# A change to a kernel

A Trainium2 kernel in raw Bass. Each change is traced through the code before it is run; then its result is given, and at the end why.

## The inputs

From the reference program:

~~~python
kernel_name = 'mk_hybrid_d1_jaxref_r4_0a09bd'
~~~

The reference program's inputs, by name, type and shape:

~~~text
L0_attn_a_sequence: float32 [1, 4096, 256]
L0_attn_a_A: float32 [256, 16]
L0_attn_a_W_B: float32 [16, 256]
L0_attn_a_b_B: float32 [16]
L0_attn_a_W_C: float32 [16, 256]
L0_attn_a_b_C: float32 [16]
L0_attn_a_W_Delta: float32 [1, 256]
L0_attn_a_b_Delta: float32 [1]
L0_attn_a_bias_Delta: float32 [1]
L0_attn_b_Wq: float32 [256, 256]
L0_attn_b_bq: float32 [256]
L0_attn_b_Wk: float32 [256, 256]
L0_attn_b_bk: float32 [256]
L0_attn_b_Wv: float32 [256, 256]
L0_attn_b_bv: float32 [256]
L0_attn_b_Wo: float32 [256, 256]
L0_attn_b_bo: float32 [256]
L0_ffn_theta: float32 [256, 256]
L0_ffn_phi: float32 [256, 256]
L0_ffn_theta_noise: float32 [256, 256]
L0_ffn_phi_noise: float32 [256, 256]
~~~

## The kernel

This version passes the check below. Parts that the changes do not touch are left out, as marked.

~~~python
from contextlib import ExitStack
import numpy as np
import concourse.bass as bass
from concourse import mybir
F32 = mybir.dt.float32
BF16 = mybir.dt.bfloat16
ACT = mybir.ActivationFunctionType
ALU = mybir.AluOpType
AXX = mybir.AxisListType.X
P = 128
S = 4096
D = 256
DH = D // P
NT = S // P
TPC = 4
CH = TPC * P
NC = S // CH
NS = 16
CPT = P // NS
NJ = D // CPT
NJH = NJ // DH
SC = 1024
NSC = S // SC
WBUF = 6
NT_SCAN = NJ * NSC
BY_DVE = (0, 3, 6)
TPS = SC // P
H = 16
DK = D // H
EPS = 1e-5
NPART = 3
Q_SLOTS = (0, 0, 1, 1, 0, 2)
K_SLOTS = (0, 1, 0, 1, 2, 0)
Q_TWIN, K_TWIN = Q_SLOTS[:4], K_SLOTS[:4]
LANE = DK * len(Q_TWIN)
KR = DK * len(Q_SLOTS)
KM = KR + NPART
SCALE = 0.25
QH = S // 2
QC = QH // CH
NKT = S // P
QB = S // 4
NB = 4 * H
BS = NKT // 2
STEPS = 4 * BS
# ... lines 46 to 53 stand in the diff
TURN_AT = 7
SLOTS = MAXU + 1
TWO_PI = 2 * np.pi
C1, C2 = 6.28125, float(np.float32(TWO_PI - 6.28125))
C3 = TWO_PI - C1 - C2
ROUND = 1.5 * 2 ** 23
PI_IN = 3.1415925
class Chain:
    def __init__(self, eng, done, base=0):
        self.eng, self.done, self.base, self.n = eng, done, base, 0
    def link(self, ins):
        ins.then_inc(self.done, 1)
        self.n += 1
        self.eng.wait_ge(self.done, self.base + self.n)
class Mem:
    pass
KB = 256
ARENA = 168
def place(mem, kb, shape, dt=F32):
    words = int(np.prod(shape)) * (2 if dt == BF16 else 4) // 4
    flat = mem.arena[:, kb * KB:kb * KB + words]
    if dt == BF16:
        flat = flat.bitcast(BF16)
    names = "abcd"[:len(shape)]
    if len(shape) == 1:
        return flat
    return flat.rearrange(f"p ({' '.join(names)}) -> p {' '.join(names)}", **dict(zip(names, shape)))
def make_sems(nc, ctx, stage, names):
    return [ctx.enter_context(nc.semaphore(f"{stage}_{n}")) for n in names.split()]
def later(n):
    return not isinstance(n, int) or n > 0
def ends_apart(eng, n, body):
    body(0, True, False)
    for i in range(1, n - 1):
        body(i, False, False)
    body(n - 1, False, True)
def norm_and_project(nc, mem, io, ctx):
    def sb(name, shape, dt):
        return ctx.enter_context(nc.sbuf_tensor(name, shape, dt))
    w_bcd = place(mem, 160, [DH, 3, P])
    bias = sb("bias_bcd", [P, 4], F32)
    recip_a = sb("recip_a", [P, NJ], F32)
    mask = sb("channel_mask", [P, CPT], F32)
# ... lines 97 to 101 left out
    tp = mem.banks[:, 6:8, :]
    pb = mem.banks[:, 0:6, :].rearrange("p (i n) t -> p i n t", i=2)
    (loaded, consts, pool_step, gather_step, sums_done, stats_done, std_ready, rstd_ready, xn_ready, t_ready, xnt_ready,
     proj_ready, proj_read, neg_ready, exp_ready, ln_ready, bias_ready,
     soft_added, angles_loaded, angle_step, table_step) = make_sems(
        nc, ctx, "np", "loaded consts poolstep gatherstep sums stats std rstd xn t xnt proj projread neg "
        "exp ln bias softadded anglesloaded anglestep tablestep")
    x_loaded = make_sems(nc, ctx, "np", " ".join(f"x{i}" for i in range(NC)))
    mem.norm = Mem()
    mem.norm.loaded, mem.norm.consts, mem.norm.gather_step, mem.norm.angle_step = loaded, consts, gather_step, angle_step
    mem.norm.proj_read, mem.norm.neg_ready, mem.norm.soft_added = proj_read, neg_ready, soft_added
    def tiles(i):
        return slice(i * TPC, (i + 1) * TPC)
    def cols(i):
        return slice(i * CH, (i + 1) * CH)
# ... lines 117 to 135 left out
    mem.norm.minus_abs, mem.norm.outputs, mem.norm.project = minus_abs, outputs, project
# ... lines 137 to 241 left out
    def scalar(act):
# ... lines 243 to 246 left out
        def copy_turned(i):
            act.wait_ge(t_ready, i + 1)
            nc.scalar.activation(mem.x_t[:, :, cols(i)], tp, ACT.Copy).then_inc(xnt_ready, 1)
# ... lines 250 to 298 left out
UT = 2
NU_F = NT // UT
EARLY_U = NU_F // 2
EARLY_T = EARLY_U * UT
class FfnUnits:
    def __init__(self, nc, mem, ctx, stage, xn, xnt, sq, amp, tp, ri):
        def sb(name, shape):
            return ctx.enter_context(nc.sbuf_tensor(f"{stage}_{name}", shape, F32))
        self.nc, self.mem = nc, mem
# ... lines 308 to 313 left out
        (self.std_ready, self.rstd_ready, self.shift_ready, self.xn_ready, self.t_ready, self.xnt_ready, self.ri_ready,
         self.sq_ready, self.sum_ready, self.amp_ready, self.x_ready, self.stats_done, self.sums_done) = make_sems(
            nc, ctx, stage, "std rstd shift xn t xnt ri sq sum amp x stats sums")
# ... lines 317 to 332 left out
    def act_copy_turned(self, act, u):
# ... lines 334 to 336 left out
        self.nc.scalar.activation(self.xnt(u), self.tp(u), ACT.Copy).then_inc(self.xnt_ready, 1)
# ... lines 338 to 451 left out
def load_early(mem, sp, step):
    now, keys = slice(0, QB), slice(0, QH)
    for n in range(len(Q_TWIN)):
# ... lines 455 to 464 left out
        if step == 3:
            blocks = rows_of(mem, 1, K_TWIN[n], 0, keys).rearrange("r s (b o t) -> (r s) b o t", o=2, t=CH)
# ... lines 467 to 482 left out
def scan_to_projection(nc, mem, io, ctx):
# ... lines 484 to 488 left out
    decay = mem.banks[:, 0:4, :].rearrange("p (a b) t -> p a (b t)", a=2)
    xr = mem.banks[:, 4:6, :].rearrange("p b t -> p (b t)")
    yb = mem.banks[:, 6:8, :].rearrange("p b t -> p (b t)")
# ... lines 492 to 502 left out
    units = FfnUnits(nc, mem, ctx, "f1", xn=lambda u: place(mem, u % 2 * 2, [UT, D]),
# ... lines 504 to 506 left out
                     tp=lambda u: xr[:, u % 2 * CH:(u % 2 + 1) * CH].rearrange("p (h t) -> p h t", h=DH),
# ... lines 508 to 520 left out
    xnt = place(mem, 28, [2, DH, CH])
    parts = place(mem, 36, [NU, NPART, CH], BF16)
    cross = place(mem, 112, [NU, CH])
    roped = place(mem, 120, [NU, CH])
    rest = place(mem, 128, [NU, CH])
    tp = yb.rearrange("p (h t) -> p h t", h=DH)
    vb = xr.rearrange("p (k d) -> p k d", k=TPC)
    qb = decay.rearrange("p a (b t) -> p (a b) t", t=CH)
# ... lines 529 to 532 left out
    mem.parts_stored, mem.values_read, mem.pairs_read = stored, v_read, roped_ready
    def chunk(i):
        return slice(i * CH, (i + 1) * CH)
# ... lines 536 to 563 left out
    def tensor(pe):
        def spread_x(n):
# ... lines 566 to 568 left out
            for b in range(SC // CH):
                last = nc.tensor.matmul(
                    x_bank(n)[:, b * CH:(b + 1) * CH], mem.spread[:, j % NJH, :],
                    mem.x_t[:, j // NJH, c * SC + b * CH:c * SC + (b + 1) * CH], start=True, stop=True)
# ... lines 573 to 600 left out
        def sum_pair(one, two, b):
# ... lines 602 to 605 left out
            for n in (one, two):
                g, r = channels(n) % NJH // 4, channels(n) % 4
                last = nc.tensor.matmul(
                    yb[32 * g:32 * g + 32, b * CH:(b + 1) * CH], mem.gather[:, channels(n), :],
                    hc(n)[:, b * CH:(b + 1) * CH], start=(r == 0), stop=(r == 3), tile_position=(0, 32 * g))
# ... lines 611 to 621 left out
        units.pe_turn(pe, 0)
        pe.wait_ge(scan_done, NT_SCAN - 1)
        units.pe_products(pe, 0)
        scan_tile(NT_SCAN - 1)
        sum_pair(NT_SCAN - 2, NT_SCAN - 1, 1)
        pe.wait_ge(scan_done, NT_SCAN)
        units.pe_products(pe, 1)
        turn_y(NSC * DH)
        for u in range(2, NU_F - 1):
            units.pe_products(pe, u)
            if u == EARLY_U + 1:
                out_bias()
        def turn(i):
            if i < 2:
                pe.wait_ge(xn_by_dve, i + 1)
            else:
                pe.wait_ge(xn_by_act, i - 1)
            if i > 0:
                pe.wait_ge(xnt_ready, i)
            for h in range(DH):
                for k in range(TPC):
                    last = nc.tensor.transpose(tp[:, h, k * P:(k + 1) * P], xn[:, i % 2, k, h * P:(h + 1) * P],
                                               mem.ident[:])
            last.then_inc(t_ready, 1)
        def values(i):
            if i > 0:
                pe.wait_ge(v_read, i)
            for k in range(TPC):
                for h in range(DH):
                    last = nc.tensor.matmul(vb[:, k, :], xnt[:, i % 2, h, k * P:(k + 1) * P], w_v[:, h, :],
                                            start=(h == 0), stop=(h == DH - 1))
            last.then_inc(v_ready, 1)
        def half_pairs(i, n):
            if i > 0:
                pe.wait_ge(roped_ready, (i - 1) * NU + n + 1)
            for h in range(DH):
                last = nc.tensor.matmul(qb[:, n, :], w_qk[:, n // 2, h, n % 2 * P:(n % 2 + 1) * P],
                                        xnt[:, i % 2, h, :], start=(h == 0), stop=(h == DH - 1))
            last.then_inc(qk_ready, 1)
        pe.wait_ge(bias_added, 1)
        turn(0)
        units.pe_products(pe, NU_F - 1)
        pe.wait_ge(weights_loaded, 48)
# ... lines 665 to 671 stand in the diff
            half_pairs(i, 1)
            if i + 1 < NC:
# ... lines 674 to 679 stand in the diff
            if k >= 2:
                act.wait_ge(y_turned, k - 1)
            nc.scalar.activation(ysb, yb, ACT.Copy).then_inc(y_copied, 1)
        def late_exps():
            for q in range(LATE, NSC):
                act.wait_ge(mem.norm.neg_ready, q + 1)
                nc.scalar.activation(mem.soft[:, q, :], mem.soft[:, q, :], ACT.Exp).then_inc(exp_ready, 1)
        def late_logs():
            for q in range(LATE, NSC):
                act.wait_ge(exp_ready, q - LATE + 1)
                nc.scalar.activation(mem.soft[:, q, :], mem.soft[:, q, :], ACT.Ln, bias=1.0).then_inc(ln_ready, 1)
        def soft_here(n):
            if n // NJ < LATE and n % NJ < 4:
                act.wait_ge(mem.norm.soft_added, n // NJ + 1)
            if n // NJ >= LATE and n % NJ < 4:
                act.wait_ge(soft_added, n // NJ - LATE + 1)
        def decay_less_one(n):
            if not by_pool(n):
                return
            m, j = pool_before(n), channels(n)
            soft_here(n)
            if m >= 2:
                act.wait_ge(u_pool, m - 1)
            nc.scalar.activation(less[:, m % 2, :], mem.delta[:, cols(n)], ACT.Exp,
                                 scale=mem.a_scale[:, j:j + 1]).then_inc(early_decay, 1)
            act.wait_ge(early_decay, m + 1)
            nc.scalar.activation(less[:, m % 2, :], less[:, m % 2, :], ACT.Copy, bias=-1.0).then_inc(less_ready, 1)
        def save_carry(n):
            act.wait_ge(scan_done, n + 1)
            nc.scalar.activation(mem.carry[:, channels(n):channels(n) + 1], st[:, n % 2, SC - 1:SC],
                                 ACT.Copy).then_inc(carry_saved, 1)
        for n in range(NT_SCAN):
            if n >= 2:
                act.wait_ge(scan_done, n - 1)
            if n < 2:
                act.wait_ge(mem.norm.proj_read, NC - 1 + n)
            soft_here(n)
            nc.scalar.activation(decay[:, n % 2, :], mem.delta[:, cols(n)], ACT.Exp,
                                 scale=mem.a_scale[:, channels(n):channels(n) + 1]).then_inc(decay_ready, 1)
            if n >= 2 and n - 2 + NJ < NT_SCAN:
                save_carry(n - 2)
            if n % NJH == 3 and n > NJH:
                copy_y(n // NJH)
# ... lines 723 to 732 left out
                act.wait_ge(mem.norm.angle_step, 10)
                nc.scalar.activation(mem.w_ffn[:], mem.w_ffn[:], ACT.Sin)
        nc.scalar.activation(std[:, 0, :], mem.eps[:], ACT.Sqrt).then_inc(table_ready, 1)
        act.wait_ge(table_ready, 1)
        def normalise(i):
            act.wait_ge(next_shift, 1 if (i + 1) * TPC <= EARLY_T else 2)
            act.wait_ge(t_ready, i - 1)
            for k in range(TPC):
                t = i * TPC + k
                last = nc.scalar.activation(xn[:, i % 2, k, :], mem.x[:, t, :], ACT.Identity, bias=shift[:, t, :],
                                            scale=mem.rstd[:, t, :])
            last.then_inc(xn_by_act, 1)
        def copy_turned(i):
            act.wait_ge(t_ready, i + 1)
            if i >= 2:
                act.wait_ge(qk_ready, (i - 1) * NU)
            nc.scalar.activation(xnt[:, i % 2], tp, ACT.Copy).then_inc(xnt_ready, 1)
        def copy_v(i):
            act.wait_ge(v_ready, i + 1)
            nc.scalar.activation(mem.v[:, i * TPC:(i + 1) * TPC, :], vb, ACT.Copy).then_inc(v_read, 1)
        def high(i, n):
            act.wait_ge(roped_ready, i * NU + n + 1)
            if i > 0:
                act.wait_ge(stored[n], i * 16)
            nc.scalar.activation(parts[:, n, 0], roped[:, n], ACT.Copy).then_inc(hi_ready, 1)
        def middle(i, n):
            act.wait_ge(rest_ready, i * NU + n + 1)
            nc.scalar.activation(parts[:, n, 1], rest[:, n], ACT.Copy).then_inc(mid_ready, 1)
        units.act_start(act)
        for u in range(NU_F):
            units.act_unit(act, u)
            if u == 0:
                copy_y(NSC * DH)
            if u == EARLY_U + 2:
                act.wait_ge(next_stats, EARLY_U)
                nc.scalar.activation(std[:, early, :], mem.mv[:, early, 1:2], ACT.Sqrt,
                                     bias=mem.eps[:, 0:1]).then_inc(next_std, 1)
        copy_turned(0)
        units.act_roots(act, NU_F - 1)
        act.wait_ge(next_stats, NU_F)
        nc.scalar.activation(std[:, late, :], mem.mv[:, late, 1:2], ACT.Sqrt,
                             bias=mem.eps[:, 0:1]).then_inc(next_std, 1)
        for i in range(NC):
# ... lines 776 to 782 stand in the diff
            if i + 1 < NC:
                copy_turned(i + 1)
            if i + 2 < NC:
                normalise(i + 2)
            high(i, 0)
            high(i, 1)
# ... lines 789 to 794 stand in the diff
    def vector(dve):
        def add_y(k, tile, half):
            dve.wait_ge(y_turned, k)
            xs = mem.x[:, tile:tile + TPS, half * P:(half + 1) * P]
            nc.vector.tensor_tensor(xs, turned_y, xs, ALU.add).then_inc(x_added, 1)
        def times_b(n):
            dve.wait_ge(xr_ready, n + 1)
            if n % NJ == 0:
                dve.wait_ge(mem.norm.proj_read, 2 * (n // NJ) + 2)
            nc.vector.tensor_tensor(w[:, n % WBUF, :], x_bank(n), mem.b_rep[:, cols(n)], ALU.mult).then_inc(w_done, 1)
        def softplus(q):
            dve.wait_ge(ln_ready, q - LATE + 1)
            z = mem.delta[:, q * SC:(q + 1) * SC]
            nc.vector.scalar_tensor_tensor(z, z, 0.0, mem.soft[:, q, :], ALU.max, ALU.add).then_inc(soft_added, 1)
        def own_u(n):
            dve.wait_ge(w_done, n + 1)
            dve.wait_ge(decay_ready, n + 1)
            nc.vector.scalar_tensor_tensor(w[:, n % WBUF, :], decay[:, n % 2, :], -1.0, w[:, n % WBUF, :], ALU.add,
                                           ALU.mult).then_inc(u_dve, 1)
        times_b(0)
        own_u(0)
        def scan_tile(n):
            j, k = channels(n), n // NJH
            if by_pool(n):
                dve.wait_ge(u_pool, pool_before(n) + 1)
                dve.wait_ge(decay_ready, n + 1)
            else:
                dve.wait_ge(u_dve, n - pool_before(n) + 1)
            if n == 0:
                dve.wait_ge(mem.norm.consts, 3)
            if n >= 2:
                dve.wait_ge(hc_done, n - 1)
            if 2 <= n < NT_SCAN - NJ + 2:
                dve.wait_ge(carry_saved, n - 1)
            elif n >= NT_SCAN - NJ + 2:
                dve.wait_ge(carry_saved, NT_SCAN - NJ)
            nc.vector.tensor_tensor_scan(st[:, n % 2, :], decay[:, n % 2, :], w[:, n % WBUF, :],
                                         mem.carry[:, j:j + 1], ALU.mult, ALU.add).then_inc(scan_done, 1)
            ahead = [m for m in range(1, NT_SCAN) if scan_before(m) == n]
            own = n + 1 < NT_SCAN and not by_pool(n + 1)
            if own and len(ahead) >= 2:
                times_b(ahead.pop(0))
            if own:
# ... lines 838 to 941 left out
                pool.wait_ge(y_done, n - 3)
            nc.gpsimd.tensor_tensor(hc(n), st[:, n % 2, :], mem.c_rep[:, cols(n)],
                                    ALU.mult).then_inc(hc_done, 1)
            if n + 3 < NT_SCAN:
                u(n + 3)
        for u in range(NU_F):
            units.pool_unit(pool, u)
        units.pool_add_amp(pool, NU_F - 1)
        pool.wait_ge(units.x_ready, NU_F)
        nc.gpsimd.memset(mem.k_rows[KR:P, :, :], 1.0).then_inc(ones_ready, 1)
        pool.wait_ge(ones_ready, 1)
        def what_hi_leaves(i, n):
            pool.wait_ge(hi_ready, i * NU + n + 1)
            if i > 0:
                pool.wait_ge(lo_ready, (i - 1) * NU + n + 1)
            nc.gpsimd.tensor_tensor(rest[:, n], roped[:, n], parts[:, n, 0],
                                    ALU.subtract).then_inc(rest_ready, 1)
        def low(i, n):
            pool.wait_ge(mid_ready, i * NU + n + 1)
            nc.gpsimd.tensor_tensor(parts[:, n, 2], rest[:, n], parts[:, n, 1],
                                    ALU.subtract).then_inc(lo_ready, 1)
        for i in range(NC):
            for n in range(0, NU, 2):
                what_hi_leaves(i, n)
                what_hi_leaves(i, n + 1)
                low(i, n)
                low(i, n + 1)
    return sync, tensor, scalar, vector, gpsimd
def attention(nc, mem, io, out, ctx):
    def sb(name, shape, dt):
        return ctx.enter_context(nc.sbuf_tensor(name, shape, dt))
    q_rows_f = place(mem, 100, [DH, QH])
    k_rows, q_rows, q_twin, k_twin = mem.k_rows, mem.q_rows, mem.q_twin, mem.k_twin
    q_twin_f = place(mem, 0, [DH, QH])
    v_ones = place(mem, 116, [2, NKT, VW])
    prob = place(mem, 48, [PBUF, QH])
    acc_sb = place(mem, 124, [2, CH])
    acc_odd = place(mem, 128, [CH])[0:P // 2]
    part_max = place(mem, 99, [2, QT, NC])
    neg_max = sb("neg_max", [P, QT], F32)
    neg_rest = sb("neg_rest", [P, QT], F32)
    neg_parts = sb("neg_parts", [P, NPART, NT], BF16)
# ... lines 984 to 991 stand in the diff
    def behind_prob(i, n, size, pattern, **sizes):
        return left[:, i + n * size:i + (n + 1) * size].rearrange(pattern, **sizes)
    units = FfnUnits(
        nc, mem, ctx, "f2",
        xn=lambda u: behind_prob(0, u % 2, 512, "p (k d) -> p k d", k=UT),
        xnt=lambda u: behind_prob(1024, u % 2, 512, "p (h t) -> p h t", h=DH),
        sq=lambda u: behind_prob(2048, u % 2, 1024, "p (k a d) -> p k a d", k=UT, a=2),
        amp=lambda u: behind_prob(4096, u % 2, 512, "p (k d) -> p k d", k=UT),
        tp=lambda u: banks[:, SB + u % 2, :].rearrange("p (h t) -> p h t", h=DH),
        ri=lambda u: banks[:, 2 + 4 * (u % 2):4 + 4 * (u % 2), :].rearrange("p k (a d) -> p k a d", a=2))
    (bias_added, sums_loaded0, sums_loaded1, recip_ready, recip_stored0, recip_stored1, att_ready, o_ready,
     o_added, out_stored) = make_sems(
        nc, ctx, "ao", "bias sumsloaded0 sumsloaded1 recip recipstored0 recipstored1 att o added stored")
    sums_loaded, recip_stored = (sums_loaded0, sums_loaded1), (recip_stored0, recip_stored1)
    att_loaded = make_sems(nc, ctx, "ao", " ".join(f"att{i}" for i in range(NC)))
    recip_loaded = make_sems(nc, ctx, "ao", " ".join(f"recip{i}" for i in range(4)))
    (first_loaded, rest_loaded, rows_loaded, ones_set, v_ready, first_ready, first_read, even_ready, odd_ready, dve_read,
     low_ready, split_step, neg_ready, turn_ready, max_copied, max_moved, half_low, half_high, s_low, s_high, exp_done,
     pv_done, acc_read, odd_moved, odd_copied, acc_summed) = make_sems(
        nc, ctx, "at", "firstloaded restloaded rowsloaded ones v firstready firstread evenready oddready dveread low "
        "splitstep neg turnready maxcopied maxmoved halflow halfhigh slow shigh exp pv accread oddmoved oddcopied accsummed")
    stored = make_sems(nc, ctx, "at", "stored0 stored1 stored2 stored3")
    LOAD = 16 * 2 * (len(Q_SLOTS) + len(Q_TWIN))
    FIRST_LOAD = 16 * 2 * len(Q_TWIN)
    REST_LOAD = 16 * (2 * len(Q_TWIN) + 2 * (len(Q_SLOTS) - len(Q_TWIN)))
    WIDE = 4
    TURN_STEP = (MAXU + TURN_AT - LEAD) // 4
    def units_done(b, u):
        return (b - 1) * MAXU + u + 1
    def lane_ready(b, u):
        return (b - 1) * (MAXU // 2) + u // 2 + 1
    def position(u):
        return u + (1 if u >= TURN_AT else 0)
    def unit_bank(b, u):
        return (b * SLOTS + position(u)) % MB
# ... lines 1027 to 1033 stand in the diff
                r = base + n * DK
                eng.dma_start(rows[r:r + DK, h % 2, cols],
                              mem.qk_parts[which, part, h * (DK // 2):(h + 1) * (DK // 2), :, cols].rearrange(
                                  "r s t -> (r s) t")).then_inc(done, 16)
    def load_even_blocks(eng, h, done, first=0):
        for n, part in enumerate(K_TWIN):
            r = LANE + n * DK
            blocks = mem.qk_parts[1, part, h * (DK // 2):(h + 1) * (DK // 2), :, :].rearrange(
                "r s (b o t) -> (r s) b o t", o=2, t=CH)
            eng.dma_start(k_twin[r:r + DK, h % 2, first:NC // 2, :], blocks[:, first:NC // 2, 0, :]).then_inc(done, 16)
    def sync(sp):
        def load(h):
            load_rows(sp, q_rows, 0, 0, Q_SLOTS, h, rows_loaded)
            load_rows(sp, k_rows, 0, 1, K_SLOTS, h, rows_loaded)
            load_rows(sp, q_twin, LANE, 0, Q_TWIN, h, rows_loaded)
            load_even_blocks(sp, h, rows_loaded)
        def store(b, last=False):
            h, q = b // 4, b % 4
            if not last:
                sp.wait_ge(acc_read, b + 1)
                sp.dma_start(acc_odd, acc_sb[P // 2:P, b % 2, :]).then_inc(odd_moved, 16)
            sp.wait_ge(acc_summed, b + 1)
            for j in range(2):
                c = 2 * q + j
                sp.dma_start(mem.att_t[h * DK:(h + 1) * DK, c * CH:(c + 1) * CH],
                             acc_sb[32 * j:32 * j + DK, b % 2, :]).then_inc(stored[q], 16)
            r = h * QC + q % 2 * 2
            sp.dma_start(mem.sums[q // 2, r:r + 2, :], acc_sb[DK:DK + 33:32, b % 2, :]).then_inc(stored[q], 16)
# ... lines 1062 to 1076 stand in the diff
            by_chunk = mem.recip[half].rearrange("(d h c) t -> h d c t", d=DH, c=QC)
            for c in range(QC):
                for h in range(H // DH):
                    sp.dma_start(recip_rows[h * DK:(h + 1) * DK, half, c, :, :],
                                 by_chunk[h:h + 1, :, c, :].broadcast_to([DK, DH, CH])
                                 ).then_inc(recip_loaded[half * 2 + c // 2], 16)
        def move_max(b):
            h, q = b // 4, b % 4
            sp.wait_ge(max_copied, b + 1)
            for n in range(NPART):
                sp.dma_start(q_rows[KR + n:KR + n + 1, h % 2, q * QB:(q + 1) * QB]
                             .rearrange("o (t q) -> o t q", q=P),
                             max_rows[n * NT + q * QT:n * NT + (q + 1) * QT, :]).then_inc(max_moved, 16)
        then = slice(QB, S)
        load_even_blocks(sp, 0, first_loaded, NC // 4)
        load_rows(sp, q_rows, 0, 0, Q_TWIN, 0, rest_loaded, cols=then)
        load_rows(sp, q_twin, LANE, 0, Q_TWIN, 0, rest_loaded, cols=then)
        load_rows(sp, q_rows, 0, 0, Q_SLOTS, 0, rest_loaded, skip=len(Q_TWIN))
        move_max(0)
        for b in range(NB - 1):
            h = b // 4
            if b == 0:
                sp.wait_ge(first_ready, 1)
                load(1)
            elif b % 4 == 0 and h < H - 1:
                sp.wait_ge(s_low, h * (3 * STEPS))
                sp.wait_ge(s_high, h * STEPS)
                sp.wait_ge(even_ready, lane_ready(b - 1, MAXU - 2))
                sp.wait_ge(odd_ready, lane_ready(b - 1, MAXU - 1))
                load(h + 1)
            if b > 0:
                store(b - 1)
            move_max(b + 1)
        sp.wait_ge(even_ready, lane_ready(NB - 1, MAXU - 2))
        load_weighed(0)
        store(NB - 2)
        spread_reciprocals(0)
        store(NB - 1, last=True)
        sp.wait_ge(s_low, H * (3 * STEPS))
        sp.wait_ge(s_high, H * STEPS)
        load_weighed(1)
        spread_reciprocals(1)
        ov = out.rearrange("a (t p) d -> (a p) t d", p=P)
# ... lines 1120 to 1127 left out
    def gpsimd(pool):
# ... lines 1129 to 1132 left out
        def copy_v(h):
            nc.gpsimd.tensor_copy(v_ones[:, h % 2, :, 0:DK], mem.v[:, :, h * DK:(h + 1) * DK]).then_inc(v_ready, 1)
# ... lines 1135 to 1151 left out
        copy_v(0)
        copy_v(1)
# ... lines 1154 to 1156 left out
        def add_odd(b):
            if b < NB - 1:
                pool.wait_ge(odd_moved, 16 * (b + 1))
            else:
                pool.wait_ge(odd_copied, 1)
                pool.wait_ge(acc_read, NB)
            even = acc_sb[0:P // 2, b % 2, :]
            nc.gpsimd.tensor_tensor(even, even, acc_odd, ALU.add).then_inc(acc_summed, 1)
        for b in range(NB):
            if b > 0:
                add_odd(b - 1)
            if b > 0 and b % 4 == 0 and b // 4 + 1 < H:
                pool.wait_ge(pv_done, b * BS)
                copy_v(b // 4 + 1)
            if b + 1 < NB:
                split_max(b + 1)
        add_odd(NB - 1)
# ... lines 1174 to 1176 left out
    def tensor(pe):
# ... lines 1178 to 1187 left out
        def max_product(out, h, t, c):
# ... lines 1189 to 1192 left out
            return nc.tensor.matmul(out, q_rows[0:LANE, par, q], k_rows[0:LANE, par, c * CH:(c + 1) * CH],
# ... lines 1194 to 1200 left out
        def turn_max(b):
            if b == NB - 1:
# ... lines 1203 to 1208 left out
        def max_stream(b, u):
            if u == MAXU + TURN_AT and b + 1 < NB:
                turn_max(b + 1)
            b, u = (b + 1, u) if u < MAXU else (b + 2, u - MAXU)
            if b < NB:
                max_unit(b, u)
        def operands(h, t, j, rows):
            kt, c = 2 * (t % BS) + j // 2, 2 * (t // BS) + j % 2
            return (k_rows[rows, h % 2, kt * P:(kt + 1) * P], q_rows[rows, h % 2, c * CH:(c + 1) * CH])
# ... lines 1218 to 1223 left out
        def bank_weighed(h, t, j):
            if t % BS == 0 and j == 0:
                pe.wait_ge(max_moved, (4 * h + t // BS + 1) * 16 * NPART)
# ... lines 1227 to 1247 left out
        def weigh(h, t):
            b, kp = 4 * h + t // BS, t % BS
# ... lines 1250 to 1254 left out
            for j in range(4):
                last = nc.tensor.matmul(acc[32 * j:32 * j + VW, :], v_ones[:, h % 2, 2 * kp + j // 2, :],
                                        prob[:, t % PBUF, j * CH:(j + 1) * CH], start=(kp == 0),
                                        stop=(kp == BS - 1), tile_position=(0, 32 * j))
            last.then_inc(pv_done, 1)
        def out_unit(i):
            half, first = i // (NU_F // 2), i % (NU_F // 2) * UT
            pe.wait_ge(att_ready, half * QC * DH + (first // TPC + 1) * DH)
            if i >= 2:
                pe.wait_ge(o_added, i - 1)
            for k in range(UT):
                for h in range(DH):
                    last = nc.tensor.matmul(sc[:, i % 2, k * D:(k + 1) * D],
                                            att_half[half][:, h, (first + k) * P:(first + k + 1) * P],
                                            mem.w_o[:, h, :], start=(h == 0), stop=(h == DH - 1))
            last.then_inc(o_ready, 1)
        def last_block_step(t, nt):
            if nt is not None:
                for j in range(4):
                    score(H - 1, nt, j)
            weigh(H - 1, t - 1)
        def step(h, t):
            b, u = 4 * h + t // BS, LEAD + 4 * (t % BS)
            nh, nt = (h, t + 1) if t < STEPS - 1 else (h + 1, 0)
            if (h, t) >= (H - 1, STEPS - BS - 1):
                last_block_step(t, nt if nh < H else None)
                return
            max_stream(b, u)
            first_half(nh, nt, 0)
            first_half(nh, nt, 1)
            max_stream(b, u + 1)
            first_half(nh, nt, 2)
            second_half(nh, nt, 0)
            first_half(nh, nt, 3)
            max_stream(b, u + 2)
            second_half(nh, nt, 1)
            second_half(nh, nt, 2)
            second_half(nh, nt, 3)
            max_stream(b, u + 3)
            if t > 0:
                weigh(h, t - 1)
            elif h > 0:
                weigh(h - 1, STEPS - 1)
        pe.wait_ge(mem.early_loaded, EARLY_LOAD)
# ... lines 1299 to 1307 stand in the diff
                pe.wait_ge(first_read, g - 1)
            for i in range(WIDE):
                max_product(wide_banks(g)[:, i, :], 0, t, m * WIDE + i).then_inc(first_ready, 1)
        pe.wait_ge(ones_set, 2)
        pe.wait_ge(rest_loaded, REST_LOAD)
        pe.wait_ge(first_read, MAXU // WIDE)
        for u in range(LEAD):
            if u == TURN_AT:
                turn_max(0)
            max_unit(1, u)
        for j in range(4):
            first_half(0, 0, j)
        for j in range(4):
            second_half(0, 0, j)
        for h in range(H):
            for t in range(STEPS):
                step(h, t)
        weigh(H - 1, STEPS - 1)
# ... lines 1326 to 1331 stand in the diff
            if u >= OUT_LAG and u < NU_F // 2 + OUT_LAG:
                out_unit(NU_F // 2 + u - OUT_LAG)
        units.pe_products_by_tile(pe)
# ... lines 1335 to 1343 stand in the diff
        def copy_turned(b):
            if b > 0:
                act.wait_ge(max_moved, b * (16 * NPART))
            act.wait_ge(turn_ready, b + 1)
            nc.scalar.activation(max_rows[:], turned(b + 1), ACT.Copy).then_inc(max_copied, 1)
        def step(h, t):
            b, kp = 4 * h + t // BS, t % BS
            if h * STEPS + t >= PBUF:
                act.wait_ge(pv_done, h * STEPS + t - PBUF + 1)
            for j in range(4):
                n = 4 * t + j
                if j == 1:
                    act.wait_ge(s_high, h * STEPS + (t + 1))
                else:
                    act.wait_ge(s_low, h * (3 * STEPS) + (3 * t + max(j, 1)))
                nc.scalar.activation(prob[:, t % PBUF, j * CH:(j + 1) * CH], sc[:, n % SB, :], ACT.Exp,
                                     scale=SCALE).then_inc(exp_done, 1)
            if kp == 1 and b > 0:
                copy_block(b - 1)
            if kp == TURN_STEP and b + 1 < NB:
                copy_turned(b + 1)
        for parts in mem.parts_stored:
            act.wait_ge(parts, 16 * NC)
        load_rows(act, k_rows, 0, 1, K_TWIN, 0, first_loaded, cols=slice(QH, S))
        load_rows(act, k_rows, 0, 1, K_SLOTS, 0, rest_loaded, skip=len(K_TWIN))
        copy_turned(0)
        for h in range(H):
            for t in range(STEPS):
                step(h, t)
        copy_block(NB - 1)
        units.act_start(act)
        for u in range(NU_F - 1):
            units.act_unit(act, u)
        units.act_square_tile(act, 0)
        units.act_roots(act, NU_F - 2)
        units.act_root_tile(act, 0)
        units.act_square_tile(act, 1)
        units.act_root_tile(act, 1)
    def vector(dve):
        def max_units(b, first, end):
            for u in range(first, end):
                dve.wait_ge(odd_ready if u % 2 else even_ready, lane_ready(b, u))
                nc.vector.tensor_reduce(part_max[:, b % 2, u // NC, u % NC:u % NC + 1], mx[:, unit_bank(b, u), :],
                                        AXX,
                                        ALU.max).then_inc(dve_read, 1)
        def row_max(b):
            parts = part_max[:, b % 2, :, :] if b > 0 else part_max[:, 0, :, 0:NC // WIDE]
            if b > 0:
                dve.wait_ge(dve_read, units_done(b, MAXU - 1))
                dve.wait_ge(neg_ready, b)
            else:
                dve.wait_ge(first_read, MAXU // WIDE)
            nc.vector.tensor_reduce(neg_max[:], parts, AXX, ALU.max, negate=True).then_inc(low_ready, 1)
        for g in range(MAXU // WIDE):
            dve.wait_ge(first_ready, (g + 1) * WIDE)
            m, t = g // QT, g % QT
            nc.vector.tensor_reduce(part_max[:, 0, t, m:m + 1], wide_banks(g), mybir.AxisListType.XY,
                                    ALU.max).then_inc(first_read, 1)
        row_max(0)
        for b in range(1, NB):
            max_units(b, 0 if b == 1 else 1, MAXU)
            if b + 1 < NB:
                max_units(b + 1, 0, 1)
            row_max(b)
        def reciprocals(half):
            dve.wait_ge(sums_loaded[half], 16)
            nc.vector.reciprocal(recip[:, half, :], sums[:, half, :]).then_inc(recip_ready, 1)
        def weigh_row(r):
            half, c, dh = r // (QC * DH), r // DH % QC, r % DH
            if dh == 0:
                dve.wait_ge(att_loaded[half * QC + c], 16)
                if c % 2 == 0:
                    dve.wait_ge(recip_loaded[half * 2 + c // 2], 16 * 2 * (H // DH))
            att = att_half[half][:, dh, c * CH:(c + 1) * CH]
            nc.vector.tensor_tensor(att, recip_rows[:, half, c, dh, :], att, ALU.mult).then_inc(att_ready, 1)
        def add_out(i):
            dve.wait_ge(bias_added, i // 2 + 1)
            dve.wait_ge(o_ready, i + 1)
            xs = mem.x[:, i * UT:(i + 1) * UT, :]
            nc.vector.tensor_tensor(xs, sc[:, i % 2, :].rearrange("p (k d) -> p k d", k=UT), xs,
                                    ALU.add).then_inc(o_added, 1)
# ... lines 1425 to 1430 stand in the diff
        units.dve_stats(dve, 0)
        add_out(2)
        dve.wait_ge(o_added, 2)
        units.dve_stats(dve, 1)
        add_out(3)
        dve.wait_ge(o_added, 3)
        units.dve_scale(dve, 0)
        units.dve_scale(dve, 1)
        units.dve_stats(dve, 2)
        add_out(4)
        add_out(5)
        reciprocals(1)
        for i in range(6, NU_F // 2):
            add_out(i)
        for u in range(NU_F):
            if u == OUT_LAG:
                for r in range(QC * DH, 2 * QC * DH):
                    weigh_row(r)
            if u + 3 < NU_F:
                dve.wait_ge(o_added, u + 4)
                units.dve_stats(dve, u + 3)
            if u + 2 < NU_F:
                units.dve_scale(dve, u + 2)
            if u >= OUT_LAG and u < NU_F // 2 + OUT_LAG:
                add_out(NU_F // 2 + u - OUT_LAG)
        units.dve_add_squares_tile(dve, 0)
        units.dve_add_amp_tile(dve, 0)
        units.dve_add_squares_tile(dve, 1)
        units.dve_add_amp_tile(dve, 1)
    return sync, tensor, scalar, vector, gpsimd
def hybrid_kernel(nc, io, out):
    with ExitStack() as ctx:
        def sb(name, shape, dt, where=ctx):
            return where.enter_context(nc.sbuf_tensor(name, shape, dt))
        mem = Mem()
        mem.x = sb("x_res", [P, NT, D], F32)
        mem.six = sb("bn_six", [P, NT, 6], F32)
        mem.mv = sb("mean_var", [P, NT, 2], F32)
        mem.rstd = sb("rstd", [P, NT, 1], F32)
        mem.ident = sb("ident", [P, P], F32)
        mem.ident_b = sb("ident_b", [P, P], BF16)
        mem.eps = sb("eps", [P, 1], F32)
        mem.w_ffn = sb("w_ffn", [P, DH, 2 * D], F32)
        mem.a_scale = sb("a_scale", [P, NJ], F32)
        mem.carry = sb("carry", [P, NJ], F32)
        mem.arena = sb("arena", [P, ARENA * KB], F32)
        mem.x_t = place(mem, 0, [DH, S])
        mem.b_rep = place(mem, 48, [S])
        mem.delta = place(mem, 64, [S])
        mem.c_rep = place(mem, 80, [S])
        mem.soft = place(mem, 96, [NSC, SC])
        mem.spread = place(mem, 32, [NJH, P])
        mem.gather = place(mem, 164, [NJ, 32])
        mem.w_o = place(mem, 96, [DH, D])
        mem.b_o = place(mem, 98, [1, D])
        mem.v = place(mem, 136, [NKT, D])
        mem.q_twin = place(mem, 0, [2, S], BF16)
        mem.k_twin = place(mem, 16, [2, NC // 2, CH], BF16)
        mem.k_rows = place(mem, 80, [2, S], BF16)
        mem.q_rows = place(mem, 100, [2, S], BF16)
        mem.early_loaded, = make_sems(nc, ctx, "at", "earlyloaded")
        mem.qk_parts = nc.dram_tensor("qk_parts", [2, NPART, D // 2, 2, S], BF16, kind="Internal").ap()
        mem.att_t = nc.dram_tensor("att_t", [D, S], F32, kind="Internal").ap()
        mem.recip = nc.dram_tensor("att_recip", [2, H * QC, CH], F32, kind="Internal").ap()
        mem.sums = nc.dram_tensor("att_sums", [2, H * QC, CH], F32, kind="Internal").ap()
        mem.banks = ctx.enter_context(nc.psum_tensor("banks", [P, 8, CH], F32))
        first = norm_and_project(nc, mem, io, ctx)
        middle, last = scan_to_projection(nc, mem, io, ctx), attention(nc, mem, io, out, ctx)
        with nc.Block() as block:
            @block.sync
            def _(sp):
# ... lines 1502 to 1519 left out
def rope_tables():
    freq = (1.0 / np.float32(10000.0) ** (np.arange(0, DK, 2, dtype=np.float32) / np.float32(DK))).astype(np.float32)
    ang = (np.arange(S, dtype=np.float32)[None, :] * freq[:, None]).astype(np.float32)
    return np.stack([np.tile(np.cos(ang), (H, 1)), np.tile(np.sin(ang), (H, 1))]).astype(np.float32)
def kernel(**inputs):
# ... lines 1525 to 1527 left out
    halves = lambda w: w.reshape(*w.shape[:-1], H, 2, DK // 2).swapaxes(-3, -2)
# ... lines 1529 to 1554 left out
~~~

## The check

Each version is built for the chip and then run in the instruction-level simulator with its race detector on. The run must end, and the outputs must be finite and agree with the reference within bounds. A version can fail by a data race, a semaphore race, a deadlock, NaN or inf, wrong values, a read of memory that it has not written, or a refusal by the build. The simulator fills memory that was never written with NaN and refuses most reads of bytes that still belong to an earlier tile.

## Change 1, to the kernel above

~~~diff
--- before.py
+++ after.py
@@ -46,8 +46,9 @@
 SB = 4
 MB = 3
 VW = 32
+LATE_V = NC - 1
 PBUF = 4
-OUT_LAG = 2
+OUT_LAG = 4
 QT = QB // P
 MAXU = QT * NC
 LEAD = 19
@@ -665,7 +666,8 @@
         pe.wait_ge(units.xnt_ready, NU_F)
         for i in range(NC):
             pe.wait_ge(xnt_ready, i + 1)
-            values(i)
+            if i < LATE_V:
+                values(i)
             if i == 0:
                 pe.wait_ge(units.sq_ready, NU_F)
             half_pairs(i, 0)
@@ -674,6 +676,8 @@
                 turn(i + 1)
             half_pairs(i, 2)
             half_pairs(i, 3)
+        for i in range(LATE_V, NC):
+            values(i)
     def scalar(act):
         def copy_y(k):
             act.wait_ge(y_done, k * NJH)
@@ -776,7 +780,8 @@
             if i > 0:
                 high(i - 1, 2)
                 high(i - 1, 3)
-            copy_v(i)
+            if i < LATE_V:
+                copy_v(i)
             if i > 0:
                 middle(i - 1, 2)
                 middle(i - 1, 3)
@@ -789,6 +794,7 @@
             middle(i, 0)
             middle(i, 1)
         high(NC - 1, 2)
+        copy_v(NC - 1)
         high(NC - 1, 3)
         middle(NC - 1, 2)
         middle(NC - 1, 3)
@@ -984,8 +990,8 @@
     max_rows = sb("max_rows", [NPART * NT, P], BF16)
     banks = mem.banks
     sc, acc, mx = banks[:, 0:SB, :], banks[:, SB, :], banks[:, SB + 1:SB + 1 + MB, :]
-    sums = place(mem, 24, [2, CH])[0:H * QC]
-    recip = place(mem, 28, [2, CH])[0:H * QC]
+    sums = place(mem, 24, [2, H * QC * CH // P])
+    recip = place(mem, 28, [2, H * QC * CH // P])
     recip_rows = place(mem, 136, [2, QC, DH, CH])
     att_half = (q_twin_f, q_rows_f)
     left = prob.rearrange("p a q -> p (a q)")
@@ -1027,7 +1033,7 @@
     def turned(b):
         return mx[:, (b * SLOTS + TURN_AT) % MB, :].bitcast(BF16)[0:NPART * NT, 0:P]
     def wide_banks(g):
-        return banks[:, (g + 1) % 2 * WIDE:((g + 1) % 2 + 1) * WIDE, :]
+        return banks[:, g % 2 * WIDE:(g % 2 + 1) * WIDE, :]
     def load_rows(eng, rows, base, which, slots, h, done, skip=0, cols=slice(0, S)):
         for n, part in enumerate(slots):
             if n >= skip:
@@ -1062,15 +1068,17 @@
         def load_weighed(half):
             for q in (2 * half, 2 * half + 1):
                 sp.wait_ge(stored[q], 16 * 3 * H)
-            sp.dma_start(sums[:, half, :], mem.sums[half]).then_inc(sums_loaded[half], 16)
+            sp.dma_start(sums[:, half, :], over_partitions(mem.sums[half])).then_inc(sums_loaded[half], 16)
             for c in range(QC):
                 i = half * QC + c
                 sp.dma_start(att_half[half][:, :, c * CH:(c + 1) * CH],
                              mem.att_t[:, i * CH:(i + 1) * CH].rearrange("(h p) t -> p h t", p=P)
                              ).then_inc(att_loaded[i], 16)
+        def over_partitions(rows):
+            return rows.rearrange("r (a t) -> (r a) t", t=H * QC * CH // P)
         def spread_reciprocals(half):
             sp.wait_ge(recip_ready, half + 1)
-            sp.dma_start(mem.recip[half], recip[:, half, :]).then_inc(recip_stored[half], 16)
+            sp.dma_start(over_partitions(mem.recip[half]), recip[:, half, :]).then_inc(recip_stored[half], 16)
             sp.wait_ge(recip_stored[half], 16)
             if half == 0:
                 sp.wait_ge(v_ready, H)
@@ -1299,9 +1307,9 @@
         for g in range(MAXU // WIDE):
             m, t = g // QT, g % QT
             if g == 0:
+                pe.wait_ge(mem.pairs_read, NC * 2 * DH)
+            if g == 1:
                 pe.wait_ge(mem.values_read, NC)
-            if g == 1:
-                pe.wait_ge(mem.pairs_read, NC * 2 * DH)
             if g == QT:
                 pe.wait_ge(first_loaded, FIRST_LOAD)
             if g >= 2:
@@ -1326,6 +1334,7 @@
         for i in range(NU_F // 2):
             out_unit(i)
         pe.wait_ge(acc_read, NB)
+        pe.wait_ge(odd_copied, 1)
         units.pe_turn(pe, 0)
         for u in range(NU_F - 1):
             units.pe_products(pe, u)
@@ -1335,9 +1344,6 @@
     def scalar(act):
         def copy_block(b):
             act.wait_ge(pv_done, (b + 1) * BS)
-            if b == NB - 1:
-                act.wait_ge(acc_summed, NB - 1)
-                nc.scalar.activation(acc_odd, acc[P // 2:P, :], ACT.Copy).then_inc(odd_copied, 1)
             if b >= 2:
                 act.wait_ge(stored[(b - 2) % 4], ((b - 2) // 4 + 1) * (16 * 3))
             nc.scalar.activation(acc_sb[:, b % 2, :], acc[:], ACT.Copy).then_inc(acc_read, 1)
@@ -1425,6 +1431,11 @@
         reciprocals(0)
         for r in range(QC * DH):
             weigh_row(r)
+        def copy_odd_sums():
+            dve.wait_ge(pv_done, NB * BS)
+            dve.wait_ge(acc_summed, NB - 1)
+            nc.vector.tensor_copy(acc_odd, acc[P // 2:P, :]).then_inc(odd_copied, 1)
+        copy_odd_sums()
         add_out(0)
         add_out(1)
         dve.wait_ge(o_added, 1)
~~~

### Trace

1. Hunks in order.
   - Constants: `LATE_V = NC - 1` = 7; `OUT_LAG` 2 to 4.
   - PE projection: `values(7)` moves behind all `half_pairs`; touches banks 4-5, `v_ready`, `xnt`.
   - ACT projection: `copy_v(7)` moves behind `high(7, 2)`; touches `v_read`.
   - `sums` and `recip` become [128, 2, 256] at KB 24 and 28.
   - `wide_banks(g)`: even g on banks 0-3, odd g on banks 4-7.
   - SP: `over_partitions` reshapes `mem.sums` and `mem.recip`.
   - PE attention: the waits on `pairs_read` and `values_read` swap between g = 0 and 1.
   - PE tail: a new wait on `odd_copied`.
   - ACT `copy_block`: the `acc_odd` copy and its `acc_summed` wait are removed.
   - DVE: `copy_odd_sums` added, reading `acc` (bank 4), writing `acc_odd`, incrementing `odd_copied`.

2. Can the late `values(7)` deadlock? PE at i = 7 issues `half_pairs(7, 0..3)`, the last waiting for `roped_ready` >= 6*4+4 = 28, then `values(7)` waits for `v_read` >= 7, met by `copy_v(6)`. ACT's `high(7, 2)` needs `roped_ready` 31, from pairs PE has already issued; then `copy_v(7)` needs `v_ready` 8. For i = 0 and i = 3 the order is the old one. No cycle appears.

3. Are its operands still intact? `xnt[:, 1]` would next be written by `copy_turned(9)`, which does not exist. `xnt` spans KB 28-36; the early row buffers sit at 0-24, 80-96 and 100-116. The place of `w_v` and the waits before the calls of `load_early` are left out, so nothing further is concluded there.

4. Wide groups: g = 0 writes banks 0-3, where `qb` lived. `pe.wait_ge(mem.pairs_read, NC * 2 * DH)` is 32 = NC*NU, every release of `qb`. g = 1 writes banks 4-7: `vb` in 4-5 is released by `values_read` 8, and `tp` in 6-7 by the `xnt_ready` 8 that PE waited for at i = 7. A middle group, g = 7, waits for `first_read` 6, so g = 5 in the same banks has been reduced. MAXU = 8*8 = 64 gives 16 groups; g = 15 ends in banks 4-7, and PE waits for `first_read` 16 before `max_unit` or scores. DVE uses the same `wide_banks`, so both sides agree.

5. Reshape: H*QC = 64 rows of 512; 64*512/128 = 256. "r (a t) -> (r a) t" gives a = 2 and 128 rows of 256, a mergeable contiguous view. The SBUF side is [128, 256] per half. Reciprocal is elementwise, and the store applies the same map, so `by_chunk` sees the old DRAM layout after `recip_stored` 16. Each tile is 512 fp32, 2 KiB per partition: KB 24-26 and 28-30, clear of `k_twin` (16-24) and `q_twin_f` (0-16). `over_partitions` is defined before the first call of `load_weighed`. Values agree.

6. Does OUT_LAG = 4 starve DVE? At u = 4 it needs `o_added` 8, and `add_out(0..7)` precede. At u = 5 it needs 9; `add_out(8)` was issued at u = 4. At u = 8 it needs 12, with `add_out(11)` issued at u = 7. At u = 12 it needs 16, with `add_out(15)` issued at u = 11. PE issues `out_unit(8..15)` at u = 4..11, inside `range(15)`. At u = 4 DVE issues `dve_scale(6)` before waiting on PE's `out_unit(8)`; with lag 2 it issued `dve_scale(4)` before PE's u = 2, the same distance. The bodies of `pe_products` are left out. The margin is exact but sufficient.

7. Does moving the odd copy make a cycle? DVE finishes `reciprocals(0)` and rows 0-7. Their reciprocals come from `spread_reciprocals(0)`, which SP reaches after `store(62)`, needing `acc_read` 63 and `acc_summed` 63, both independent of block 63's odd copy. DVE then waits for `pv_done` 64*16 = 1024, whose last increment precedes every `out_unit` on PE. Pool's `add_odd(63)` waits for `odd_copied` 1 and `acc_read` 64, then SP can make its last store. It closes without a loop.

8. SBUF side of that copy: the former reader of `acc_odd` is `add_odd(62)`; the DVE wait `acc_summed` 63 closes it, and also puts the copy after the DMA into `acc_odd`. The new reader is held by `odd_copied`. A [64, 512] fp32 PSUM source and SBUF destination are legal for Vector. PE's reuse of bank 4 as `tp(0)` is held by `acc_read` 64 and `odd_copied` 1.

9. The PSUM side: which other engine touches bank 4 then? ACT runs `copy_block(63)`: `act.wait_ge(pv_done, (b + 1) * BS)` is again 1024, then `stored[1]` >= (61//4+1)*48 = 768, then it reads `acc[:]`, all 128 partitions, into `acc_sb[:, 1]`. DVE reads `acc[P // 2:P, :]`, partitions 64-127 of the same 2 KiB bank. Formerly both reads sat in ACT's one queue. Now, is there an edge from one to the other?

10. DVE's waits are `pv_done` 1024 and `acc_summed` 63; neither contains `acc_read` 64. ACT no longer waits for `acc_summed`, and never for `odd_copied`. Its `stored[1]` 768 comes from the store of block 61, before either copy. DVE's earlier waits on `att_loaded` and `recip_loaded` descend from stores through block 62 only. So no path orders the two reads. Both become eligible on the same last `weigh`, since the reciprocal path can finish during block 63's sixteen steps.

11. Are two reads harmless? The Trainium skill's page "PSUM — Partial Sum Buffer" states that two engines on one bank and 32-partition quadrant at once raise a collision, a ScalarE read against a VectorE read included, with mostly wrong data in the readers. Here quadrants 2 and 3 of bank 4 overlap. This is a bank conflict that no semaphore excludes.

12. Weighing: the late values, bank swap, reshape and lag show no fault in printed lines. The one fault is the unordered pair `nc.vector.tensor_copy(acc_odd, acc[P // 2:P, :])` and `nc.scalar.activation(acc_sb[:, b % 2, :], acc[:], ACT.Copy)` at b = 63. The data itself is unchanged by either read, so the failure depends on read against read being counted as a bank conflict. The forecast is a data race of the PSUM kind, held with moderate confidence.

Verdict before the run: it fails with a data race (chance of passing: 45 in 100).

### Result

The version failed with a data race.

~~~text
PsumBankConflict: PSUM bank conflict (core 0): DVE READ(banks) and the earlier Activation READ(banks) both use PSUM bank 4, partitions 64-95, and nothing orders them: the earlier instruction is Activation instruction #4871 and engine DVE is only synchronized with Activation instructions through #4870.
Prior Instruction I-43795 : ACT Activation wait:S[at_stored1]>=768 out=[dt.float32@arena_set+32256:[[43008, 128], [1, 512]]] in=[dt.float32@banks_set+2048:[[4096, 128], [1, 512]], 0, 1, 0] func=ActivationFunctionType.Copy  update:S[at_accread]++1
Current Instruction I-54079 : DVE TensorCopy wait:S[at_accsummed]>=63 out=[dt.float32@arena_set+32768:[[43008, 64], [1, 512]]] in=[dt.float32@banks_set+264192:[[4096, 64], [1, 512]]]  update:S[at_oddcopied]++1
  Fil
~~~

## Trying a fix

Steps 9 to 11 found this. The message's earlier Activation #4871, waiting `at_stored1` >= 768, is `copy_block(63)`; the DVE TensorCopy, waiting `at_accsummed` >= 63, is `copy_odd_sums`. DVE is synchronized only through #4870, so bank 4, partitions 64-95, is unguarded. The message breaks off at "Fil".

~~~diff
--- before.py
+++ after.py
@@ -1433,5 +1433,5 @@
             weigh_row(r)
         def copy_odd_sums():
-            dve.wait_ge(pv_done, NB * BS)
+            dve.wait_ge(acc_read, NB)
             dve.wait_ge(acc_summed, NB - 1)
             nc.vector.tensor_copy(acc_odd, acc[P // 2:P, :]).then_inc(odd_copied, 1)
~~~

`acc_read` 64 is incremented by ACT's last read of bank 4, which itself waits for `pv_done` 1024, so the new wait orders DVE's read behind both the last matmul and ACT. `copy_block(63)` needs only `pv_done` and block 61's store, neither waiting on DVE's copy, so no cycle appears. The remaining risk is a fault further on, in the tail with `OUT_LAG` 4 or the reshaped reciprocals, whose left-out unit bodies cannot be checked. Chance of passing: 86 in 100.

The patched version passed the check.

The run confirms that the wait for `acc_read` cures the bank conflict in the simulator; the patched version was not run on a chip. The forecast's "ACT's last read of bank 4" is false: `tp(0)` is `banks[:, SB + u % 2, :]`, also bank 4, read by ACT later; it is ACT's last read of `acc`. The overlap of the two copies is given up, and DVE's work behind its copy now also waits for ACT's copy. No hunk is proven alone.

## Why change 1 failed

The deciding rule is the simulator's bank check, and the Trainium skill's "PSUM — Partial Sum Buffer" states the same: two engines may not use one bank and quadrant at once, reads against reads included.

Before the change both reads sat in Activation's strict FIFO queue, which kept them apart without a semaphore. On a chip, overlapping reads could do harm: that page measured `PSUM_COLLISION` and wrong read data for this engine pair.

The trace in hindsight. The forecast of the trace was right. Steps 9 to 11 decided it: they name the two reads, the missing edge, and the read-against-read rule. The result settles the doubt in step 12 whether two reads count as a conflict.

Step 3 leaves the place of `w_v` and the waits before the calls of `load_early` open, since those lines are left out, and step 6 rests on the left-out bodies of `pe_products`. Step 10's remark that the reciprocal path "can finish during block 63's sixteen steps" is a timing guess, not needed for the missing edge. The patched version keeps the late values, bank swap, reshape and `OUT_LAG = 4` of steps 2 to 6, so the simulator accepts them together.

To carry over. When one of two accesses to the same PSUM bank and 32-partition quadrant, reads included, moves from one engine's queue to another, look for a chain of waits that orders one access behind the other, directly or through other instructions. A shared wait on the matmul that fills the bank orders neither read against the other.
